# A change to a kernel

A Trainium2 kernel in raw Bass. Each change is traced through the code before it is run; then its result is given, and at the end why.

## The inputs

From the reference program:

~~~python
kernel_name = 'mk_gnn_preln_d1_gnn_r8_ac0864'
_drawn_inputs = setup_inputs
def setup_inputs(seed: int=0):
    np.random.seed(seed)
    _w = jnp.asarray
    def _rec_inputs():
        import jax
        import jax.numpy as jnp
        _gk = jax.random.key(seed)
        x = -0.0005121 + 1.001 * jax.random.normal(jax.random.fold_in(_gk, 1), (12500, 64), jnp.float32)
        src = jax.random.randint(jax.random.fold_in(_gk, 2), (200000,), 0, 12500, jnp.int32)
        dst = jnp.minimum((12500 * jax.random.uniform(jax.random.fold_in(_gk, 3), (200000,)) ** 2.0).astype(jnp.int32), 99999)
        _o = jnp.argsort(dst, stable=True)
        src = src[_o]
        dst = dst[_o]
        return (x, src, dst)
    x, src, dst = _rec_inputs()
    def _L0_gnn_setup():
        import jax, jax.numpy as jnp
        import numpy as np
        N_NODES = 6250
        N_EDGES = 100000
        D_FEAT = 64
        D_HID = 128
        key = jax.random.key(seed)
        k_hid, k_w1, k_w2, k_src, k_dst = jax.random.split(key, 5)
        hid = jax.random.normal(k_hid, (N_NODES, D_FEAT), dtype=jnp.float32)
        W1 = jax.random.normal(k_w1, (2 * D_FEAT, D_HID), dtype=jnp.float32) * (1.0 / np.sqrt(2 * D_FEAT))
        b1 = jnp.zeros((D_HID,), dtype=jnp.float32)
        W2 = jax.random.normal(k_w2, (D_HID, D_FEAT), dtype=jnp.float32) * (1.0 / np.sqrt(D_HID))
        b2 = jnp.zeros((D_FEAT,), dtype=jnp.float32)
        src_idx = jax.random.randint(k_src, (N_EDGES,), 0, N_NODES, dtype=jnp.int64 if jax.config.jax_enable_x64 else jnp.int32)
        dst_idx = jax.random.randint(k_dst, (N_EDGES,), 0, N_NODES, dtype=jnp.int64 if jax.config.jax_enable_x64 else jnp.int32)
        return {'hid': hid, 'W1': W1, 'b1': b1, 'W2': W2, 'b2': b2, 'src_idx': src_idx, 'dst_idx': dst_idx}
    _L0_gnn_all = _L0_gnn_setup()
    _L0_gnn_in = {k: v for k, v in _L0_gnn_all.items() if k in ('W1', 'b1', 'W2', 'b2')}
    del _L0_gnn_all
    return {'x': x, 'src': src, 'dst': dst, 'L0_gnn_W1': _L0_gnn_in['W1'], 'L0_gnn_b1': _L0_gnn_in['b1'], 'L0_gnn_W2': _L0_gnn_in['W2'], 'L0_gnn_b2': _L0_gnn_in['b2']}
def setup_inputs(seed=0):
    import zlib
    import numpy as np
    out = dict(_drawn_inputs(seed))
    spreads = {'L0_gnn_b1': (0.0, 0.1), 'L0_gnn_b2': (0.0, 0.1)}
    factors = {}
    for name, (base, spread) in spreads.items():
        noise = np.random.default_rng([zlib.crc32(name.encode()), seed]).standard_normal(out[name].shape)
        drawn = base * np.exp(spread * noise) if base else spread * noise
        out[name] = jnp.asarray(drawn.astype(out[name].dtype))
    for name, factor in factors.items():
        out[name] = (out[name] * factor).astype(out[name].dtype)
    return out
~~~

## The kernel

This version passes the check below. Parts that the changes do not touch are left out, as marked.

~~~python
from contextlib import ExitStack
import concourse.bass as bass
from concourse import mybir
F32 = mybir.dt.float32
BF16 = mybir.dt.bfloat16
I32 = mybir.dt.int32
ALU = mybir.AluOpType
ACT = mybir.ActivationFunctionType
AX = mybir.AxisListType
NODES, FEAT, HID, EDGES = 12500, 64, 128, 200000
EPS = 1e-5
NP = 125
NT = NODES // NP
PAIRS = NT // 2
SPLIT = 112
UNIT = 4
UNITS = -(-PAIRS // UNIT)
LOADS = (0, 1, 3, 6, 9, UNITS)
STAGES, HS = 4, 2
WIN = 128
QE = 512
QUADS = -(-EDGES // QE)
FULL = EDGES // QE
REST = EDGES - FULL * QE
CHUNKS = -(-EDGES // 128)
QT = -(-QUADS // 128)
RAW, RAW_A = 10, 6
RAW_AFTER = {3: 1, 4: 3, 5: 5, 6: 7, 7: 9, 8: 11, 9: 12}
RING = 36
WINDOWS = 8
MEMBERS = 4
COUNTS = 8
GROUP_SIZES = ((128, 4), (320, 2), (QT * 128, 1))
def groups():
    first, sizes = 0, []
    for to, size in GROUP_SIZES:
        while first < min(to, QUADS):
            sizes.append(range(first, min(first + size, QUADS)))
            first += size
    return sizes
GROUPS = groups()
GROUP = [i for i, quads in enumerate(GROUPS) for _ in quads]
FAR = 255.0
PAD = 65535
MOST = NODES // WIN + 2
ACOLS = 12800
BT = 4
BATCHES = NT // BT
LATE = 4
RISE = NODES / (EDGES / QE) ** 2
def last_quad(b):
    if b == BATCHES - 1:
        return QUADS - 1
    n = 0
    while RISE * max(n + 1 - LATE, 0) ** 2 < BT * NP * (b + 1) + 1:
        n += 1
    return n
MEAN_GROUP = [min(GROUP[last_quad(b)] + 1, len(GROUPS) - 1) for b in range(BATCHES)]
MEAN_AT = [GROUPS[i][-1] + 2 for i in MEAN_GROUP]
assert len(set(MEAN_AT)) == BATCHES
STORES = (0, 4, 8, 12, 16, 20, 23, 24, BATCHES)
def gnn_kernel(nc, x, src, dst, W1, b1, W2, b2, out):
    p_table = nc.dram_tensor("p_table", [NODES, HID], F32).ap()
    q_table = nc.dram_tensor("q_table", [NODES + WIN, HID], F32).ap()
    ctx = ExitStack()
    with ctx:
        def sb(name, shape, dt=F32):
            return ctx.enter_context(nc.sbuf_tensor(name, shape, dt))
        def sem(name):
            return ctx.enter_context(nc.semaphore(name))
        def sems(names):
            return [sem(n) for n in names.split()]
        ident = sb("ident", [128, 128])
        ident16 = sb("ident16", [128, 128], BF16)
        columns = sb("columns", [128, WIN])
        rows_f = sb("rows_f", [128, 1])
        eps = sb("eps", [128, 1])
        zeros = sb("zeros", [128, 128])
        w1 = sb("w1", [128, 2, 2, HID])
# ... lines 80 to 84 left out
        two, diff, var, rstd, shift_n = (sb(n, [NP, NT]) for n in ("two", "diff", "var", "rstd", "shift_n"))
        r_two, r_diff, r_var, r_rstd, r_shift = (
            sb(n, [128, 4 * RAW]) for n in ("r_two", "r_diff", "r_var", "r_rstd", "r_shift"))
        hs = sb("hs", [NP, HS, 2 * UNIT, FEAT])
        most, inverse = sb("most", [NP, 2, BT]), sb("inverse", [NP, 2, BT])
        acc = sb("acc", [128, ACOLS])
        sums = acc[0:FEAT + 1, :]
        count = sb("count", [128, COUNTS])
        sums_u = sb("sums_u", [HID, 2, WIN])
        raw_stats = sums_u[:, :, :].rearrange("p k w -> p (k w)")[:, 0:24 * RAW].rearrange("p (j s) -> p j s", s=6)
        NE = QT * QE
        ZERO_DVE, ZERO_ACT = (2 * NE, 2 * NE + 3800), (2 * NE + 3800, 2 * NE + 6600)
# ... lines 97 to 113 left out
        src_e = sb("src_e", [128, QT * 512], I32)
        rel_e = sb("rel_e", [128, QT * 512])
        rel_q = sb("rel_q", [128, QT, QE], BF16)
        g = sb("g", [128, RING, 4 * HID])
        slots = g[:, :, :].rearrange("p k c -> p (k c)")
        P_AT, UNIT_COLS = RAW * 512, 2 * UNIT * HID
        HT_AT = RING * 512 - PAIRS * NP
        RAW_AT = HT_AT - 4 * RAW * FEAT
        HT_SLOT, RAW_SLOT = HT_AT // 512, RAW_AT // 512
# ... lines 123 to 125 left out
        raw_t = sb("raw_t", [128, 2, 2, 128])
        spans_i = raw_t[0:1, :, :, :].rearrange("o n k e -> o (n k e)").bitcast(I32)
        work = sb("work", [128, STAGES * UNIT_COLS])
        q_stage = [work[0:NP, k * UNIT_COLS:(k + 1) * UNIT_COLS] for k in range(STAGES)]
        qw = work[:, 0:1024].rearrange("p (k h) -> p k h", k=WINDOWS)
        member = work[:, 1024:3072].rearrange("p (k c w) -> p k c w", k=MEMBERS, c=4)
        spreads = [work[:, 3072:3584], work[:, 3584:4096], raw_t[:, :, :, :].rearrange("p n k e -> p (n k e)")]
        windows_of = member[0:1, 1, :, :].rearrange("o c w -> o (c w)").bitcast(I32)
        bank = [ctx.enter_context(nc.psum_tensor(f"bank{i}", [128, 512], F32)) for i in range(8)]
        z_bank, u_bank, row_bank = [bank[0], bank[1], bank[5]], bank[2:4], bank[4]
        o = bank[7][0:NP, WIN:WIN + BT * (FEAT + 1)].rearrange("p (t f) -> p t f", t=BT)
        v_bank = bank[6][0:FEAT + 1, 0:WIN]
        columns_p = bank[7][:, 0:WIN]
        h_bank, rows_bank = bank[0:2], (bank[2:4], bank[4:6])
        idents, consts, pads, w1_zero, eps_there, zeroed, ident16_done, fold_done = sems(
            "idents consts pads w1_zero eps_there zeroed ident16_done fold_done")
        w_in, b1_in, w2_in, b2_in, idx_in, src_in, dst_in, q_pad = sems(
            "w_in b1_in w2_in b2_in idx_in src_in dst_in q_pad")
        x_in = [sem(f"x_in{n}") for n in range(len(LOADS) - 1)]
# ... lines 145 to 152 left out
        src_cast, src_psum, src_table, dst_cast, dst_psum, dst_table, row_table = sems(
            "src_cast src_psum src_table dst_cast dst_psum dst_table row_table")
# ... lines 155 to 157 left out
                "span_psum span_done_i worst_done_i widest_done")
        v_zero, columns_done = sems("v_zero columns_done")
        gathered = [sem(f"gathered{k}") for k in range(RING)]
        window_in = [sem(f"window_in{k}") for k in range(WINDOWS)]
        row_done, spread_done, zq_done, z_done, r_done, u_psum, u_copied, v_psum, v_done = sems(
            "row_done spread_done zq_done z_done r_done u_psum u_copied v_psum v_done")
        o_psum, most_done, inverse_done, mean_done, out_done = sems("o_psum most_done inverse_done mean_done out_done")
        windows_shifted, windows_counted, rows_in, rows_used, w_loaded, m_made, m_turned, m_spread, q_spread, z_made, \
            r_made, counted, u_made, u_moved, v_made, item_done, all_added = sems(
# ... lines 167 to 173 left out
        def pairs(tiles):
            return tiles.rearrange("p (b j) f -> p b (j f)", j=2)
        def columns_of(table, t):
            return table[:, 512 * t:512 * (t + 1)].rearrange("e (q c) -> e c q", c=4)
        def tile_of(b):
            return b[:, :].rearrange("e (c q) -> e c q", c=4)
        def edges_of(table, t):
            if t == 0:
                return table[:, t, :].rearrange("q (e c) -> q c e", c=4)
            return table[:, t, :].rearrange("q (c e) -> q c e", c=4)
        def chunks_of(n):
            return CHUNKS - 4 * n if n == QUADS - 1 else 4
        def unit_pairs(u):
            return min(UNIT, PAIRS - UNIT * u)
        def banks_of(u):
            return -(-unit_pairs(u) // 2)
        def banks_to(u):
            return sum(banks_of(k) for k in range(u))
        def all_out(k):
            return 32 * len(range(k, UNITS, STAGES))
        def slot(n):
            return n % RING
        def rows_landed(n):
            return 64 * (n // RING - (slot(n) < RAW)) + 16 * chunks_of(n)
        def first_nodes(eng, n):
            _, nodes = nc.values_load_multi_w_load_instructions(
                base_i[0:1, n:min(n + 8, QUADS)], engines=[eng.engine], min_val=0, max_val=NODES - 1,
                skip_runtime_bounds_check_because="dst holds nodes")
            return nodes
        def if_one_window(eng, fast, general):
            eng.wait_ge(widest_done, 1)
            most_nodes = eng.value_load(widest[0:1, 0:1], min_val=0, max_val=NODES + WIN)
            with eng.If(most_nodes < WIN):
                fast()
            with eng.Else():
                general()
        def window_start(eng, low_n, j):
            return nc.s_assert_within(eng.snap(low_n + j * WIN), 0, NODES - 1, skip_runtime_bounds_check_because=
                                      "the quad's windows start at or below its largest dst")
        def first_rows_in(eng):
            eng.wait_ge(raw_p_done, RAW)
            for k in range(RAW, RING):
                eng.wait_ge(gathered[k], 64)
        def items(eng, per_quad, per_window, after=None):
# ... lines 218 to 231 left out
        def _(sp):
            def load_edges(what, to, loaded):
                at = (QT - 1) * 128 * QE
                rows = FULL - (QT - 1) * 128
                sp.dma_start(to[:, 0:QT - 1, :],
                             what[0:at].rearrange("(t p e) -> p t e", p=128, e=QE)).then_inc(loaded, 16)
                sp.dma_start(to[0:rows, QT - 1, :],
                             what[at:at + rows * QE].rearrange("(p e) -> p e", e=QE)).then_inc(loaded, 16)
                sp.dma_start(to[rows:rows + 1, QT - 1, 0:REST],
                             what[FULL * QE:EDGES].rearrange("(p e) -> p e", p=1)).then_inc(loaded, 16)
            sp.dma_start(idx_raw[:, :].rearrange("p (n c) -> p n c", c=4),
                         src[0:RAW * QE].rearrange("(n p c) -> p n c", p=128, c=4)).then_inc(idx_in, 16)
            for n, (u, to) in enumerate(zip(LOADS, LOADS[1:])):
                b = slice(UNIT * u, min(UNIT * to, PAIRS))
                tiles = pairs(xs[:, 2 * b.start:2 * b.stop, :])
                sp.dma_start(tiles[0:SPLIT], x_v[0:SPLIT, b, :]).then_inc(x_in[n], 16)
                sp.dma_start(tiles[SPLIT:NP], x_v[SPLIT:NP, b, :]).then_inc(x_in[n], 16)
            sp.wait_ge(pads, 1)
            load_edges(src, src_i, src_in)
            def store_units(table, stage, staged, stored):
                for u in range(UNITS):
                    b = slice(UNIT * u, UNIT * u + unit_pairs(u))
                    rows = stage[u % STAGES].rearrange("p (b h) -> p b h", h=2 * HID)[:, 0:unit_pairs(u), :]
                    sp.wait_ge(staged, banks_to(u + 1))
                    sp.dma_start(table[0:SPLIT, b, :], rows[0:SPLIT]).then_inc(stored[u % STAGES], 16)
                    sp.dma_start(table[SPLIT:NP, b, :], rows[SPLIT:NP]).then_inc(stored[u % STAGES], 16)
            store_units(p_v, p_stage, p_staged, p_out)
            sp.wait_ge(pads, 2)
            load_edges(dst, dst_i, dst_in)
            sp.wait_ge(zeroed, 1)
            sp.dma_start(q_table[NODES:NODES + WIN, :], zeros[0:WIN, :]).then_inc(q_pad, 16)
            store_units(q_v, q_stage, q_staged, q_out)
            for k in range(STAGES):
                sp.wait_ge(q_out[k], all_out(k))
            sp.wait_ge(q_pad, 16)
            sp.wait_ge(windows, 1)
            def store_means(k):
                b, to = STORES[k], STORES[k + 1]
                tiles, s = pairs(xs[:, BT * b:BT * to, :]), slice(BT * b // 2, BT * to // 2)
                sp.wait_ge(mean_done, to)
                sp.dma_start(out_v[0:SPLIT, s, :], tiles[0:SPLIT]).then_inc(out_done, 16)
                sp.dma_start(out_v[SPLIT:NP, s, :], tiles[SPLIT:NP]).then_inc(out_done, 16)
            def fast():
                stores = 0
                for n in range(QUADS):
                    if n % 8 == 0:
                        firsts = first_nodes(sp, n)
                    i = GROUP[n]
                    if n == GROUPS[i][0]:
                        k = i % WINDOWS
                        if i >= WINDOWS:
                            sp.wait_ge(zq_done, GROUPS[i - WINDOWS][-1] + 1)
                        sp.dma_start(qw[:, k, :], q_table[bass.ds(firsts[n % 8], WIN), :]).then_inc(window_in[k], 16)
                    if n == MEAN_AT[STORES[stores + 1] - 1] + WINDOWS + 3:
                        store_means(stores)
                        stores += 1
                while stores < len(STORES) - 1:
                    store_means(stores)
                    stores += 1
            def general():
                def load_general(n, j, m):
                    low_n = sp.value_load(base_i[0:1, bass.ds(n, 1)], min_val=0, max_val=NODES - 1)
                    at = window_start(sp, low_n, j)
                    sp.wait_ge(item_done, m)
                    sp.dma_start(qw[:, 0, :], q_table[bass.ds(at, WIN), :]).then_inc(w_loaded, 16)
                items(sp, None, load_general)
                for k in range(len(STORES) - 1):
                    store_means(k)
            if_one_window(sp, fast, general)
            sp.wait_ge(out_done, 32 * (len(STORES) - 1))
        @block.gpsimd
        def _(pool):
# ... lines 304 to 337 left out
            def fast():
                for n in range(RING, QUADS):
                    gather(n)
            def general():
                first_rows_in(pool)
                pool.wait_ge(src_table, QT)
                for n in range(QUADS):
                    pool.wait_ge(rows_used, n + 1)
                    for j in range(4):
                        nc.gpsimd.indirect_dma_start(
                            out=g[:, 0, j * HID:(j + 1) * HID], out_offset=None, in_=p_table,
                            in_offset=bass.IndirectOffsetOnAxis(ap=src_e[:, 4 * n + j:4 * n + j + 1], axis=0))\
                            .then_inc(rows_in, 16)
# ... lines 351 to 354 left out
        def _(act):
# ... lines 356 to 365 left out
            def no_sums(at, to):
                nc.scalar.copy(sums[:, at:to], zeros[0:FEAT + 1, 0:1].to_broadcast([FEAT + 1, to - at]))\
                    .then_inc(v_zero, 1)
            no_sums(*ZERO_ACT)
            act.wait_ge(eps_there, 1)
            def root_of(n, rows, to):
                act.wait_ge(m2_done, n + 1)
                nc.scalar.activation(to, to, ACT.Sqrt, bias=eps[0:rows, :], scale=1.0 / FEAT).then_inc(std_done, 1)
            def load_root(n):
                s = slice(2 * UNIT * LOADS[n], min(2 * UNIT * LOADS[n + 1], NT))
                root_of(n, NP, var[:, s])
            def ht_of(u):
                b = slice(UNIT * u, UNIT * u + unit_pairs(u))
                act.wait_ge(ht_psum, u + 1)
                nc.scalar.activation(ht[:, b, :], h_bank[u % 2][:, 0:NP * unit_pairs(u)]
                                     .rearrange("p (b n) -> p b n", n=NP), ACT.Relu).then_inc(ht_done, 1)
            def p_of(u):
                act.wait_ge(p_psum, u + 1)
                if u >= STAGES:
                    act.wait_ge(p_out[u % STAGES], 32 * (u // STAGES))
                for m in range(banks_of(u)):
                    nc.scalar.copy(p_stage[u % STAGES][:, 512 * m:512 * (m + 1)],
                                   rows_bank[u % 2][m][0:NP, :]).then_inc(p_staged, 1)
            def src_of(t, b):
                act.wait_ge(src_psum, t + 1)
                nc.scalar.copy(columns_of(src_e, t), tile_of(b)).then_inc(src_table, 1)
# ... lines 392 to 401 left out
            def raw_h_of(n):
                act.wait_ge(shift_done, len(LOADS) + (n >= RAW_A))
                for j in range(4 * n, 4 * n + 4):
                    last = nc.scalar.activation(raw_h[:, j, :], raw_h[:, j, :], ACT.Relu,
                                                bias=r_shift[:, j:j + 1], scale=r_rstd[:, j:j + 1])
                last.then_inc(raw_h_done, 1)
            def raw_t_of(n):
                act.wait_ge(raw_psum, n + 1)
                if n >= 2:
                    act.wait_ge(raw_p_psum, n - 1)
                nc.scalar.copy(raw_t[:, n % 2, :, :],
                               h_bank[n % 2][:, 0:256].rearrange("p (k e) -> p k e", k=2)).then_inc(raw_turned, 1)
            def raw_p_of(n):
                act.wait_ge(raw_p_psum, n + 1)
                nc.scalar.copy(g[:, n, :], bank[6 + n % 2][:, :]).then_inc(raw_p_done, 1)
# ... lines 417 to 428 left out
            act.wait_ge(dst_psum, QT)
            act.wait_ge(row_table, QT)
            no_sums(0, 2 * NE)
            def relu(n):
                w = HID * chunks_of(n)
                act.wait_ge(z_done, n + 1)
                nc.scalar.activation(g[:, slot(n), 0:w], g[:, slot(n), 0:w], ACT.Relu).then_inc(r_done, 1)
            def copy_sums(i):
                act.wait_ge(u_psum, GROUPS[i][-1] + 1)
                nc.scalar.copy(sums_u[:, i % 2, :], u_bank[i % 2][:, 0:WIN]).then_inc(u_copied, 1)
            def fast():
                for n in range(QUADS + 1):
                    if n < QUADS:
                        relu(n)
                    if n >= 1 and n - 1 == GROUPS[GROUP[n - 1]][-1]:
                        copy_sums(GROUP[n - 1])
            def general():
                first_rows_in(act)
                def window_general(n, j, m):
                    act.wait_ge(m_turned, m)
                    nc.scalar.copy(spreads[0], row_bank[:, :]).then_inc(m_spread, 1)
                    act.wait_ge(z_made, m)
                    nc.scalar.activation(g[:, 2, :], g[:, 1, :], ACT.Relu).then_inc(r_made, 1)
                    act.wait_ge(u_made, m)
                    nc.scalar.copy(sums_u[:, 0, :], u_bank[0][:, 0:WIN]).then_inc(u_moved, 1)
                items(act, None, window_general)
            if_one_window(act, fast, general)
        @block.vector
        def _(dve):
            nc.vector.memset(src_i[:, QT - 1, :], 0).then_inc(pads, 1)
            nc.vector.memset(w1[:, :, :, :], 0.0).then_inc(w1_zero, 1)
            nc.vector.memset(dst_i[:, QT - 1, :], PAD).then_inc(pads, 1)
            nc.vector.memset(eps[:, :], EPS).then_inc(eps_there, 1)
            nc.vector.memset(zeros[:, :], 0.0).then_inc(zeroed, 1)
            dve.wait_ge(idents, 2)
            nc.vector.tensor_copy(fold[:, :], ident[0:FEAT + 1, 0:FEAT + 1]).then_inc(fold_done, 1)
            nc.vector.tensor_copy(ident16[:, :], ident[:, :]).then_inc(ident16_done, 1)
            nc.vector.memset(sums[:, ZERO_DVE[0]:ZERO_DVE[1]], 0.0).then_inc(v_zero, 1)
            def squares_of(n, st, a_two, a_diff, a_var):
                dve.wait_ge(stats_done, n + 1)
                nc.vector.tensor_tensor(a_two, st[:, :, 1], st[:, :, 4], ALU.add).then_inc(two_done, 1)
                nc.vector.tensor_tensor(a_diff, st[:, :, 1], st[:, :, 4], ALU.subtract).then_inc(diff_done, 1)
                nc.vector.tensor_tensor(a_var, st[:, :, 2], st[:, :, 5], ALU.add).then_inc(var_done, 1)
                dve.wait_ge(diff_done, n + 1)
                nc.vector.scalar_tensor_tensor(a_diff, a_diff, 16.0, a_diff, ALU.mult, ALU.mult).then_inc(sq_done, 1)
                dve.wait_ge(var_done, n + 1)
                dve.wait_ge(sq_done, n + 1)
                nc.vector.tensor_tensor(a_var, a_var, a_diff, ALU.add).then_inc(m2_done, 1)
            def scales_of(n, a_two, a_std, a_rstd, a_shift):
                dve.wait_ge(std_done, n + 1)
                nc.vector.reciprocal(a_rstd, a_std).then_inc(rstd_done, 1)
                dve.wait_ge(rstd_done, n + 1)
                dve.wait_ge(two_done, n + 1)
                nc.vector.scalar_tensor_tensor(a_shift, a_two, -0.5, a_rstd, ALU.mult, ALU.mult).then_inc(shift_done, 1)
            def load_tiles(n):
                return slice(2 * UNIT * LOADS[n], min(2 * UNIT * LOADS[n + 1], NT))
            def load_stats(n):
                s = load_tiles(n)
                dve.wait_ge(x_in[n], 32)
                for t in range(s.start, s.stop):
                    last = nc.vector.bn_stats(stats[:, t, :], xs[:, t, :])
                last.then_inc(stats_done, 1)
                squares_of(n, stats[:, s, :], two[:, s], diff[:, s], var[:, s])
            def load_scales(n):
                s = load_tiles(n)
                scales_of(n, two[:, s], var[:, s], rstd[:, s], shift_n[:, s])
            def normalise(u):
                load = max(n for n in range(len(LOADS) - 1) if LOADS[n] <= u)
                dve.wait_ge(shift_done, load + 1)
                if u >= HS:
                    dve.wait_ge(ht_psum, u - HS + 1)
                for i in range(2 * unit_pairs(u)):
                    t = 2 * UNIT * u + i
                    last = nc.vector.tensor_scalar(hs[:, u % HS, i, :], xs[:, t, :], rstd[:, t:t + 1],
                                                   shift_n[:, t:t + 1], ALU.mult, ALU.add)
                last.then_inc(h_done, 1)
# ... lines 505 to 515 left out
            def raw_scales(n, at, to):
                dve.wait_ge(raw_in[at > 0], 64 * (to - at))
                for j in range(4 * at, 4 * to):
                    last = nc.vector.bn_stats(raw_stats[:, j, :], raw_h[:, j, :])
                last.then_inc(stats_done, 1)
                s = slice(4 * at, 4 * to)
                squares_of(n, raw_stats[:, s, :], r_two[:, s], r_diff[:, s], r_var[:, s])
                scales_of(n, r_two[:, s], r_var[:, s], r_rstd[:, s], r_shift[:, s])
            def q_of(u):
                dve.wait_ge(q_psum, u + 1)
                if u >= STAGES:
                    dve.wait_ge(q_out[u % STAGES], 32 * (u // STAGES))
                for m in range(banks_of(u)):
                    nc.vector.tensor_tensor(q_stage[u % STAGES][:, 512 * m:512 * (m + 1)]
                                            .rearrange("p (t h) -> p t h", h=HID),
                                            rows_bank[(UNITS + u) % 2][m][0:NP, :].rearrange("p (t h) -> p t h", h=HID),
                                            b1_all[:, :].unsqueeze(1).to_broadcast([NP, 4, HID]),
                                            ALU.add).then_inc(q_staged, 1)
# ... lines 534 to 542 left out
            dve.wait_ge(dst_cast, 1)
            nc.vector.tensor_reduce(low[:, :], dst_f[:, :, :], AX.X, ALU.min).then_inc(low_done, 1)
            nc.vector.tensor_reduce(high[:, 0:QT - 1], dst_f[:, 0:QT - 1, :], AX.X, ALU.max).then_inc(high_done, 1)
            nc.vector.scalar_tensor_tensor(real[:, :], dst_f[:, QT - 1, :], float(PAD), dst_f[:, QT - 1, :],
                                           ALU.is_lt, ALU.mult).then_inc(real_done, 1)
            dve.wait_ge(real_done, 1)
            nc.vector.tensor_reduce(high[:, QT - 1:QT], real[:, :], AX.X, ALU.max).then_inc(high_done, 1)
            dve.wait_ge(consts, 3)
            for t in range(QT):
                nc.vector.tensor_scalar(limit[:, t:t + 1], rows_f[:, :], float(128 * t - LATE), 0.0,
                                        ALU.add, ALU.max).then_inc(limit_done, 1)
            dve.wait_ge(limit_done, QT)
            nc.vector.scalar_tensor_tensor(limit[:, :], limit[:, :], RISE, limit[:, :],
# ... lines 556 to 562 left out
            for k, (to, size) in enumerate(GROUP_SIZES):
                shape = [128, (to - first) // size, size]
                quads, lows = base[:, first:to].rearrange("p (k j) -> p k j", j=size), real[:, first:first + shape[1]]
                nc.vector.tensor_reduce(lows, bank[0][:, first:to].rearrange("p (k j) -> p k j", j=size), AX.X, ALU.min)                    .then_inc(lows_done, 1)
                dve.wait_ge(lows_done, k + 1)
                nc.vector.tensor_copy(quads, lows.unsqueeze(2).to_broadcast(shape)).then_inc(base_done, 1)
                first = to
            dve.wait_ge(base_done, len(GROUP_SIZES))
# ... lines 571 to 577 left out
            nc.vector.scalar_tensor_tensor(worst[:, :], early[:, :], float(WIN), span[:, :],
                                           ALU.mult, ALU.add).then_inc(worst_done, 1)
            for t in range(QT):
                nc.vector.tensor_scalar(rel_q[:, t, :].rearrange("q (c e) -> q c e", c=4), edges_of(dst_f, t),
                                        low_group[:, t:t + 1], FAR, ALU.subtract, ALU.min).then_inc(row_table, 1)
            dve.wait_ge(span_psum, 2)
            nc.vector.tensor_copy(worst_i[:, :], bank[2][0:1, :]).then_inc(worst_done_i, 1)
            dve.wait_ge(worst_done_i, 1)
            nc.vector.tensor_reduce(widest[:, :], worst_i[:, 0:QUADS], AX.X, ALU.max).then_inc(widest_done, 1)
            nc.vector.tensor_copy(spans_i[:, :], bank[1][0:1, :]).then_inc(span_done_i, 1)
            nc.vector.tensor_copy(base_i[:, :], base[0:1, :]).then_inc(windows, 1)
            for t in range(QT):
# ... lines 590 to 596 left out
                dve.wait_ge(q_out[k], all_out(k))
            def spread_of(n):
                w = 128 * chunks_of(n)
                dve.wait_ge(row_done, n + 1)
                nc.vector.tensor_scalar(spreads[n % 3][:, 0:w], row_bank[:, 0:w], rows_f[:, :], 0.0,
                                        ALU.is_equal, ALU.add, accum_out=count[:, n % COUNTS:n % COUNTS + 1])\
                    .then_inc(spread_done, 1)
            def members_of(n):
                if n >= MEMBERS:
                    dve.wait_ge(u_psum, n - MEMBERS + 1)
                nc.vector.tensor_tensor(member[:, n % MEMBERS, :, :],
                                        columns_p.unsqueeze(1).to_broadcast([128, 4, WIN]),
                                        rel_e[:, 4 * n:4 * n + 4].unsqueeze(2).to_broadcast([128, 4, WIN]),
                                        ALU.is_equal)
            def add_rows(n):
                w = HID * chunks_of(n)
                rows_n = g[:, slot(n), 0:w]
                dve.wait_ge(zq_done, n + 1)
                if n < RAW:
                    dve.wait_ge(raw_p_done, n + 1)
                else:
                    dve.wait_ge(gathered[slot(n)], rows_landed(n))
                nc.vector.tensor_tensor(rows_n, z_bank[n % 3][:, 0:w], rows_n, ALU.add).then_inc(z_done, 1)
            def add_sums(i, at):
                v = sums[:, bass.ds(at, WIN)]
                dve.wait_ge(v_psum, i + 1)
                nc.vector.tensor_tensor(v, v, v_bank, ALU.add).then_inc(v_done, 1)
            def means(b):
                k = b % 2
                dve.wait_ge(o_psum, b + 1)
                if b >= 2:
                    dve.wait_ge(mean_done, b - 1)
                nc.vector.tensor_scalar(most[:, k, :], o[:, :, FEAT], 1.0, None, ALU.max).then_inc(most_done, 1)
                dve.wait_ge(most_done, b + 1)
                nc.vector.reciprocal(inverse[:, k, :], most[:, k, :]).then_inc(inverse_done, 1)
# ... lines 632 to 635 left out
                                                          xs[:, t, :], ALU.mult, ALU.add)
                last.then_inc(mean_done, 1)
            def fast():
                spread_of(0)
                spread_of(1)
                dve.wait_ge(dst_table, QT)
                dve.wait_ge(columns_done, 1)
                dve.wait_ge(windows, 1)
                members_of(0)
                dve.wait_ge(v_zero, 4)
                for n in range(QUADS + 4):
                    if n + 2 < QUADS:
                        spread_of(n + 2)
                    if n < QUADS:
                        add_rows(n)
                    if n + 1 < QUADS:
                        if n - 1 in MEAN_AT:
                            dve.wait_ge(o_psum, MEAN_AT.index(n - 1) + 1)
                        members_of(n + 1)
                    if 2 <= n < QUADS + 2:
                        if (n - 2) % 8 == 0:
                            firsts = first_nodes(dve, n - 2)
                        i = GROUP[n - 2]
                        if n - 2 == GROUPS[i][-1]:
                            add_sums(i, firsts[GROUPS[i][0] % 8])
                    for b in range(BATCHES):
                        if MEAN_AT[b] + 1 == n:
                            means(b)
# ... lines 664 to 675 left out
                def window_general(n, j, m):
                    low_n = dve.value_load(base_i[0:1, bass.ds(n, 1)], min_val=0, max_val=NODES - 1)
                    at = window_start(dve, low_n, j)
                    v = sums[:, bass.ds(at, WIN)]
                    gathers = dve.to_reg((n + 1) * 64)
                    dve.wait_ge(item_done, m)
                    for k in range(4):
                        last = nc.vector.tensor_scalar(member[:, 0, k, :], columns[:, :], shift[:, bass.ds(j, 1)],
                                                       rel_e[:, bass.ds(n * 4 + k, 1)], ALU.add, ALU.is_equal)
                    last.then_inc(m_made, 1)
                    dve.wait_ge(m_spread, m)
                    nc.vector.tensor_reduce(count[:, 0:1], spreads[0], AX.X, ALU.add).then_inc(counted, 1)
                    dve.wait_ge(q_spread, m)
                    dve.wait_ge(rows_in, gathers)
                    nc.vector.tensor_tensor(g[:, 1, :], z_bank[0][:, :], g[:, 0, :], ALU.add).then_inc(z_made, 1)
                    dve.wait_ge(v_made, m)
                    nc.vector.tensor_tensor(v, v, v_bank, ALU.add).then_inc(item_done, 1)
                def quad_done(n):
                    dve.sem_inc(rows_used, 1)
# ... lines 695 to 700 left out
        def _(pe):
            def turn_edges(table, t, to, psum):
                e = edges_of(table, t)
                for c in range(4):
                    last = nc.tensor.transpose(to[:, 128 * c:128 * (c + 1)], e[:, c, :], ident[:, :])
                last.then_inc(psum, 1)
            def transpose_h(u):
                pe.wait_ge(h_done, u + 1)
                if u >= 2:
                    pe.wait_ge(ht_done, u - 1)
                for i in range(unit_pairs(u)):
                    last = nc.tensor.transpose(h_bank[u % 2][:, NP * i:NP * (i + 1)],
                                               hs[:, u % HS, 2 * i:2 * i + 2, :].rearrange("p t f -> p (t f)"),
                                               ident[0:NP, 0:NP])
                last.then_inc(ht_psum, 1)
            def products(u, half, psum, to):
                for i in range(unit_pairs(u)):
                    last = nc.tensor.matmul(to[i // 2][0:NP, 2 * HID * (i % 2):2 * HID * (i % 2 + 1)],
                                            ht[:, UNIT * u + i, :], w1[:, :, half, :], start=True, stop=True)
                last.then_inc(psum, 1)
# ... lines 721 to 734 left out
            def products_q(u):
                pe.wait_ge(p_staged, banks_to(min(UNITS, UNITS - 1 + u)))
                if u >= 2:
                    pe.wait_ge(q_staged, banks_to(u - 1))
                products(u, 1, q_psum, rows_bank[(UNITS + u) % 2])
# ... lines 740 to 750 left out
            def products_raw(n):
                pe.wait_ge(raw_turned, n + 1)
                if n < 2:
                    pe.wait_ge(src_table, 1)
                else:
                    pe.wait_ge(raw_p_done, n - 1)
                for k in range(2):
                    last = nc.tensor.matmul(bank[6 + n % 2][:, 256 * k:256 * (k + 1)], raw_t[:, n % 2, k, :],
                                            w1[:, :, 0, :], start=True, stop=True)
                last.then_inc(raw_p_psum, 1)
# ... lines 761 to 794 left out
                turn_edges(dst_f, t, bank[t % 2], dst_psum)
            pe.wait_ge(w2_in, 16)
            pe.wait_ge(b2_in, 16)
            pe.wait_ge(row_table, QT)
            pe.wait_ge(ident16_done, 1)
            pe.wait_ge(dst_table, QT)
            pe.wait_ge(src_table, QT)
            pe.wait_ge(worst_done_i, 1)
            def broadcast_rows(n):
                w = 128 * chunks_of(n)
                if n:
                    pe.wait_ge(spread_done, n)
                nc.tensor.matmul(row_bank[:, 0:w], ident16[:, n % 128:n % 128 + 1].to_broadcast([128, 128]),
                                 rel_q[:, n // 128, 0:w], start=True, stop=True).then_inc(row_done, 1)
            def spread_q(n):
                pe.wait_ge(spread_done, n + 1)
                i = GROUP[n]
                if n == GROUPS[i][0]:
                    pe.wait_ge(window_in[i % WINDOWS], 16 * (i // WINDOWS + 1))
                for c in range(chunks_of(n)):
                    last = nc.tensor.matmul(z_bank[n % 3][:, HID * c:HID * (c + 1)],
                                            spreads[n % 3][:, 128 * c:128 * (c + 1)], qw[:, i % WINDOWS, :],
                                            start=True, stop=True)
                last.then_inc(zq_done, 1)
            def sum_edges(n):
                i = GROUP[n]
                pe.wait_ge(r_done, n + 1)
                for c in range(chunks_of(n)):
                    last = nc.tensor.matmul(u_bank[i % 2][:, 0:WIN], g[:, slot(n), HID * c:HID * (c + 1)],
                                            member[:, n % MEMBERS, c, :], start=n == GROUPS[i][0] and c == 0,
                                            stop=n == GROUPS[i][-1] and c == chunks_of(n) - 1)
                last.then_inc(u_psum, 1)
            def turn_counts(quads):
                for n in quads:
                    nc.tensor.matmul(v_bank[FEAT:FEAT + 1, :], count[:, n % COUNTS:n % COUNTS + 1], ident[:, :],
                                     start=n == quads[0], stop=n == quads[-1])
            def times_w2(i):
                if i:
                    pe.wait_ge(v_done, i)
                turn_counts(GROUPS[i])
                pe.wait_ge(u_copied, i + 1)
                nc.tensor.matmul(v_bank[0:FEAT, :], w2[:, :], sums_u[:, i % 2, :],
                                 start=True, stop=True).then_inc(v_psum, 1)
            def turn_sums(b):
                if b:
                    pe.wait_ge(mean_done, b)
                for i in range(BT):
                    t = BT * b + i
                    first = 2 * NP * (t // 2) + t % 2
                    last = nc.tensor.matmul(o[:, i, :], sums[:, first:first + 2 * NP - 1:2], fold[:, :],
                                            start=True, stop=True)
                last.then_inc(o_psum, 1)
            def fast():
                broadcast_rows(0)
                broadcast_rows(1)
                spread_q(0)
                for n in range(QUADS + 3):
                    if n + 2 < QUADS:
                        broadcast_rows(n + 2)
                    if n + 1 < QUADS:
                        spread_q(n + 1)
                    if 2 <= n < QUADS + 2 and n - 2 == GROUPS[GROUP[n - 2]][-1]:
                        times_w2(GROUP[n - 2])
                    if 1 <= n <= QUADS:
                        sum_edges(n - 1)
                    for b in range(BATCHES):
                        if MEAN_AT[b] == n:
                            pe.wait_ge(v_done, MEAN_GROUP[b] + 1)
                            turn_sums(b)
            def general():
                def window_general(n, j, m):
                    loads = pe.to_reg(m * 16)
                    pe.wait_ge(m_made, m)
                    for c in range(4):
                        last = nc.tensor.transpose(row_bank[:, 128 * c:128 * (c + 1)], member[:, 0, c, :], ident[:, :])
                    last.then_inc(m_turned, 1)
                    pe.wait_ge(m_spread, m)
                    pe.wait_ge(w_loaded, loads)
                    for c in range(4):
                        last = nc.tensor.matmul(z_bank[0][:, HID * c:HID * (c + 1)], spreads[0][:, 128 * c:128 * (c + 1)],
                                                qw[:, 0, :], start=True, stop=True)
                    last.then_inc(q_spread, 1)
                    pe.wait_ge(r_made, m)
                    for c in range(4):
                        last = nc.tensor.matmul(u_bank[0][:, 0:WIN], g[:, 2, HID * c:HID * (c + 1)], member[:, 0, c, :],
                                                start=c == 0, stop=c == 3)
                    last.then_inc(u_made, 1)
                    pe.wait_ge(counted, m)
                    turn_counts(range(1))
                    pe.wait_ge(u_moved, m)
                    nc.tensor.matmul(v_bank[0:FEAT, :], w2[:, :], sums_u[:, 0, :],
                                     start=True, stop=True).then_inc(v_made, 1)
                items(pe, None, window_general)
                pe.wait_ge(all_added, 1)
# ... lines 889 to 891 left out
_INS = ["x", "src", "dst", "L0_gnn_W1", "L0_gnn_b1", "L0_gnn_W2", "L0_gnn_b2"]
def kernel(**inputs):
# ... lines 894 to 899 left out
    for name in _INS:
        a = _np.ascontiguousarray(inputs[name])
        arrays[f"in_{name}_dram"] = a
        args.append(nc.dram_tensor(f"in_{name}_dram", a.shape, _mybir.dt.from_np(a.dtype), kind="ExternalInput").ap())
    out = nc.dram_tensor("out_0_dram", [NODES, FEAT], F32, kind="ExternalOutput").ap()
# ... lines 905 to 908 left out
~~~

## The check

Each version is built for the chip and then run in the instruction-level simulator with its race detector on. The run must end, and the outputs must be finite and agree with the reference within bounds. A version can fail by a data race, a semaphore race, a deadlock, NaN or inf, wrong values, a read of memory that it has not written, or a refusal by the build. The simulator fills memory that was never written with NaN and refuses most reads of bytes that still belong to an earlier tile.

## Change 1, to the kernel above

~~~diff
--- before.py
+++ after.py
@@ -29,7 +29,7 @@
 RING = 36
 WINDOWS = 8
 MEMBERS = 4
-COUNTS = 8
+COUNTS = 16
 GROUP_SIZES = ((128, 4), (320, 2), (QT * 128, 1))
 def groups():
     first, sizes = 0, []
@@ -62,6 +62,7 @@
 def gnn_kernel(nc, x, src, dst, W1, b1, W2, b2, out):
     p_table = nc.dram_tensor("p_table", [NODES, HID], F32).ap()
     q_table = nc.dram_tensor("q_table", [NODES + WIN, HID], F32).ap()
+    rel_table = nc.dram_tensor("rel_table", [QT * 128, QE], BF16).ap()
     ctx = ExitStack()
     with ctx:
         def sb(name, shape, dt=F32):
@@ -71,7 +72,6 @@
         def sems(names):
             return [sem(n) for n in names.split()]
         ident = sb("ident", [128, 128])
-        ident16 = sb("ident16", [128, 128], BF16)
         columns = sb("columns", [128, WIN])
         rows_f = sb("rows_f", [128, 1])
         eps = sb("eps", [128, 1])
@@ -85,7 +85,8 @@
         two, diff, var, rstd, shift_n = (sb(n, [NP, NT]) for n in ("two", "diff", "var", "rstd", "shift_n"))
         r_two, r_diff, r_var, r_rstd, r_shift = (
             sb(n, [128, 4 * RAW]) for n in ("r_two", "r_diff", "r_var", "r_rstd", "r_shift"))
-        hs = sb("hs", [NP, HS, 2 * UNIT, FEAT])
+        rows_b = sb("rows_b", [128, 4 * QE], BF16)
+        hs = rows_b[0:NP, :].bitcast(F32).rearrange("p (k t f) -> p k t f", k=HS, f=FEAT)
         most, inverse = sb("most", [NP, 2, BT]), sb("inverse", [NP, 2, BT])
         acc = sb("acc", [128, ACOLS])
         sums = acc[0:FEAT + 1, :]
@@ -114,6 +115,7 @@
         src_e = sb("src_e", [128, QT * 512], I32)
         rel_e = sb("rel_e", [128, QT * 512])
         rel_q = sb("rel_q", [128, QT, QE], BF16)
+        rows_of = [rel_q[:, :, :].rearrange("p t e -> p (t e)"), rows_b[:, :]]
         g = sb("g", [128, RING, 4 * HID])
         slots = g[:, :, :].rearrange("p k c -> p (k c)")
         P_AT, UNIT_COLS = RAW * 512, 2 * UNIT * HID
@@ -129,16 +131,17 @@
         q_stage = [work[0:NP, k * UNIT_COLS:(k + 1) * UNIT_COLS] for k in range(STAGES)]
         qw = work[:, 0:1024].rearrange("p (k h) -> p k h", k=WINDOWS)
         member = work[:, 1024:3072].rearrange("p (k c w) -> p k c w", k=MEMBERS, c=4)
-        spreads = [work[:, 3072:3584], work[:, 3584:4096], raw_t[:, :, :, :].rearrange("p n k e -> p (n k e)")]
+        spreads = [work[:, 3072:3584], work[:, 3584:4096], raw_t[:, :, :, :].rearrange("p n k e -> p (n k e)"),
+                   w1[:, :, :, :].rearrange("p a b h -> p (a b h)")]
         windows_of = member[0:1, 1, :, :].rearrange("o c w -> o (c w)").bitcast(I32)
         bank = [ctx.enter_context(nc.psum_tensor(f"bank{i}", [128, 512], F32)) for i in range(8)]
-        z_bank, u_bank, row_bank = [bank[0], bank[1], bank[5]], bank[2:4], bank[4]
+        z_bank, u_bank, turn_bank = [bank[0], bank[1], bank[4], bank[5]], bank[2:4], bank[4]
         o = bank[7][0:NP, WIN:WIN + BT * (FEAT + 1)].rearrange("p (t f) -> p t f", t=BT)
         v_bank = bank[6][0:FEAT + 1, 0:WIN]
         columns_p = bank[7][:, 0:WIN]
         h_bank, rows_bank = bank[0:2], (bank[2:4], bank[4:6])
-        idents, consts, pads, w1_zero, eps_there, zeroed, ident16_done, fold_done = sems(
-            "idents consts pads w1_zero eps_there zeroed ident16_done fold_done")
+        idents, consts, pads, w1_zero, eps_there, zeroed, fold_done = sems(
+            "idents consts pads w1_zero eps_there zeroed fold_done")
         w_in, b1_in, w2_in, b2_in, idx_in, src_in, dst_in, q_pad = sems(
             "w_in b1_in w2_in b2_in idx_in src_in dst_in q_pad")
         x_in = [sem(f"x_in{n}") for n in range(len(LOADS) - 1)]
@@ -158,9 +161,11 @@
                 "span_psum span_done_i worst_done_i widest_done")
         v_zero, columns_done = sems("v_zero columns_done")
         gathered = [sem(f"gathered{k}") for k in range(RING)]
+        rel_out = sem("rel_out")
+        rows_there = [sem(f"rows_there{k}") for k in range(2)]
         window_in = [sem(f"window_in{k}") for k in range(WINDOWS)]
-        row_done, spread_done, zq_done, z_done, r_done, u_psum, u_copied, v_psum, v_done = sems(
-            "row_done spread_done zq_done z_done r_done u_psum u_copied v_psum v_done")
+        spread_done, zq_done, z_done, r_done, u_psum, u_copied, v_psum, v_done = sems(
+            "spread_done zq_done z_done r_done u_psum u_copied v_psum v_done")
         o_psum, most_done, inverse_done, mean_done, out_done = sems("o_psum most_done inverse_done mean_done out_done")
         windows_shifted, windows_counted, rows_in, rows_used, w_loaded, m_made, m_turned, m_spread, q_spread, z_made, \
             r_made, counted, u_made, u_moved, v_made, item_done, all_added = sems(
@@ -261,6 +266,8 @@
             sp.wait_ge(zeroed, 1)
             sp.dma_start(q_table[NODES:NODES + WIN, :], zeros[0:WIN, :]).then_inc(q_pad, 16)
             store_units(q_v, q_stage, q_staged, q_out)
+            sp.wait_ge(row_table, QT)
+            sp.dma_start(rel_table.rearrange("(t q) e -> q t e", q=128), rel_q[:, :, :]).then_inc(rel_out, 16)
             for k in range(STAGES):
                 sp.wait_ge(q_out[k], all_out(k))
             sp.wait_ge(q_pad, 16)
@@ -271,9 +278,17 @@
                 sp.wait_ge(mean_done, to)
                 sp.dma_start(out_v[0:SPLIT, s, :], tiles[0:SPLIT]).then_inc(out_done, 16)
                 sp.dma_start(out_v[SPLIT:NP, s, :], tiles[SPLIT:NP]).then_inc(out_done, 16)
+            def load_rows(j):
+                if j >= 2:
+                    sp.wait_ge(spread_done, 4 * (j - 1))
+                sp.dma_start(rows_of[j % 2], rel_table[4 * j:4 * j + 4, :].rearrange("(o q) e -> o (q e)", o=1)
+                             .to_broadcast([128, 4 * QE])).then_inc(rows_there[j % 2], 16)
             def fast():
                 stores = 0
+                sp.wait_ge(rel_out, 16)
                 for n in range(QUADS):
+                    if n % 4 == 0:
+                        load_rows(n // 4)
                     if n % 8 == 0:
                         firsts = first_nodes(sp, n)
                     i = GROUP[n]
@@ -446,7 +461,7 @@
                 first_rows_in(act)
                 def window_general(n, j, m):
                     act.wait_ge(m_turned, m)
-                    nc.scalar.copy(spreads[0], row_bank[:, :]).then_inc(m_spread, 1)
+                    nc.scalar.copy(spreads[0], turn_bank[:, :]).then_inc(m_spread, 1)
                     act.wait_ge(z_made, m)
                     nc.scalar.activation(g[:, 2, :], g[:, 1, :], ACT.Relu).then_inc(r_made, 1)
                     act.wait_ge(u_made, m)
@@ -462,7 +477,6 @@
             nc.vector.memset(zeros[:, :], 0.0).then_inc(zeroed, 1)
             dve.wait_ge(idents, 2)
             nc.vector.tensor_copy(fold[:, :], ident[0:FEAT + 1, 0:FEAT + 1]).then_inc(fold_done, 1)
-            nc.vector.tensor_copy(ident16[:, :], ident[:, :]).then_inc(ident16_done, 1)
             nc.vector.memset(sums[:, ZERO_DVE[0]:ZERO_DVE[1]], 0.0).then_inc(v_zero, 1)
             def squares_of(n, st, a_two, a_diff, a_var):
                 dve.wait_ge(stats_done, n + 1)
@@ -563,7 +577,8 @@
             for k, (to, size) in enumerate(GROUP_SIZES):
                 shape = [128, (to - first) // size, size]
                 quads, lows = base[:, first:to].rearrange("p (k j) -> p k j", j=size), real[:, first:first + shape[1]]
-                nc.vector.tensor_reduce(lows, bank[0][:, first:to].rearrange("p (k j) -> p k j", j=size), AX.X, ALU.min)                    .then_inc(lows_done, 1)
+                nc.vector.tensor_reduce(lows, bank[0][:, first:to].rearrange("p (k j) -> p k j", j=size), AX.X, ALU.min)\
+                    .then_inc(lows_done, 1)
                 dve.wait_ge(lows_done, k + 1)
                 nc.vector.tensor_copy(quads, lows.unsqueeze(2).to_broadcast(shape)).then_inc(base_done, 1)
                 first = to
@@ -597,8 +612,10 @@
                 dve.wait_ge(q_out[k], all_out(k))
             def spread_of(n):
                 w = 128 * chunks_of(n)
-                dve.wait_ge(row_done, n + 1)
-                nc.vector.tensor_scalar(spreads[n % 3][:, 0:w], row_bank[:, 0:w], rows_f[:, :], 0.0,
+                if n % 4 == 0:
+                    dve.wait_ge(rows_there[n // 4 % 2], 16 * (n // 8 + 1))
+                row = QE * (n % 4)
+                nc.vector.tensor_scalar(spreads[n % 4][:, 0:w], rows_of[n // 4 % 2][:, row:row + w], rows_f[:, :], 0.0,
                                         ALU.is_equal, ALU.add, accum_out=count[:, n % COUNTS:n % COUNTS + 1])\
                     .then_inc(spread_done, 1)
             def members_of(n):
@@ -616,7 +633,7 @@
                     dve.wait_ge(raw_p_done, n + 1)
                 else:
                     dve.wait_ge(gathered[slot(n)], rows_landed(n))
-                nc.vector.tensor_tensor(rows_n, z_bank[n % 3][:, 0:w], rows_n, ALU.add).then_inc(z_done, 1)
+                nc.vector.tensor_tensor(rows_n, z_bank[n % 4][:, 0:w], rows_n, ALU.add).then_inc(z_done, 1)
             def add_sums(i, at):
                 v = sums[:, bass.ds(at, WIN)]
                 dve.wait_ge(v_psum, i + 1)
@@ -636,16 +653,16 @@
                                                           xs[:, t, :], ALU.mult, ALU.add)
                 last.then_inc(mean_done, 1)
             def fast():
-                spread_of(0)
-                spread_of(1)
+                for n in range(3):
+                    spread_of(n)
                 dve.wait_ge(dst_table, QT)
                 dve.wait_ge(columns_done, 1)
                 dve.wait_ge(windows, 1)
                 members_of(0)
                 dve.wait_ge(v_zero, 4)
                 for n in range(QUADS + 4):
-                    if n + 2 < QUADS:
-                        spread_of(n + 2)
+                    if n + 3 < QUADS:
+                        spread_of(n + 3)
                     if n < QUADS:
                         add_rows(n)
                     if n + 1 < QUADS:
@@ -795,25 +812,17 @@
                 turn_edges(dst_f, t, bank[t % 2], dst_psum)
             pe.wait_ge(w2_in, 16)
             pe.wait_ge(b2_in, 16)
-            pe.wait_ge(row_table, QT)
-            pe.wait_ge(ident16_done, 1)
             pe.wait_ge(dst_table, QT)
             pe.wait_ge(src_table, QT)
             pe.wait_ge(worst_done_i, 1)
-            def broadcast_rows(n):
-                w = 128 * chunks_of(n)
-                if n:
-                    pe.wait_ge(spread_done, n)
-                nc.tensor.matmul(row_bank[:, 0:w], ident16[:, n % 128:n % 128 + 1].to_broadcast([128, 128]),
-                                 rel_q[:, n // 128, 0:w], start=True, stop=True).then_inc(row_done, 1)
             def spread_q(n):
                 pe.wait_ge(spread_done, n + 1)
                 i = GROUP[n]
                 if n == GROUPS[i][0]:
                     pe.wait_ge(window_in[i % WINDOWS], 16 * (i // WINDOWS + 1))
                 for c in range(chunks_of(n)):
-                    last = nc.tensor.matmul(z_bank[n % 3][:, HID * c:HID * (c + 1)],
-                                            spreads[n % 3][:, 128 * c:128 * (c + 1)], qw[:, i % WINDOWS, :],
+                    last = nc.tensor.matmul(z_bank[n % 4][:, HID * c:HID * (c + 1)],
+                                            spreads[n % 4][:, 128 * c:128 * (c + 1)], qw[:, i % WINDOWS, :],
                                             start=True, stop=True)
                 last.then_inc(zq_done, 1)
             def sum_edges(n):
@@ -845,14 +854,11 @@
                                             start=True, stop=True)
                 last.then_inc(o_psum, 1)
             def fast():
-                broadcast_rows(0)
-                broadcast_rows(1)
                 spread_q(0)
+                spread_q(1)
                 for n in range(QUADS + 3):
                     if n + 2 < QUADS:
-                        broadcast_rows(n + 2)
-                    if n + 1 < QUADS:
-                        spread_q(n + 1)
+                        spread_q(n + 2)
                     if 2 <= n < QUADS + 2 and n - 2 == GROUPS[GROUP[n - 2]][-1]:
                         times_w2(GROUP[n - 2])
                     if 1 <= n <= QUADS:
@@ -866,7 +872,7 @@
                     loads = pe.to_reg(m * 16)
                     pe.wait_ge(m_made, m)
                     for c in range(4):
-                        last = nc.tensor.transpose(row_bank[:, 128 * c:128 * (c + 1)], member[:, 0, c, :], ident[:, :])
+                        last = nc.tensor.transpose(turn_bank[:, 128 * c:128 * (c + 1)], member[:, 0, c, :], ident[:, :])
                     last.then_inc(m_turned, 1)
                     pe.wait_ge(m_spread, m)
                     pe.wait_ge(w_loaded, loads)
~~~

### Trace

1. Hunks in order.
- `COUNTS` goes 8 to 16, so `count` grows 32 bytes per partition.
- `rel_table`, a new DRAM tensor of 512 x 512 bf16, is added.
- `ident16` goes, with its copy and `ident16_done`.
- `hs` becomes an fp32 view of the new bf16 tile `rows_b`.
- `rows_of` names `rel_q` flattened, and `rows_b`.
- `spreads` gains a fourth buffer over `w1`. `z_bank` becomes banks 0, 1, 4, 5, and `row_bank` becomes `turn_bank`.
- `row_done` goes; `rel_out` and `rows_there[0..1]` come.
- SP stores `rel_q` to `rel_table` and reloads four quads at a time, broadcast to 128 partitions.
- DVE `spread_of` reads SBUF instead of bank 4 and runs three quads ahead. A line continuation is reformatted.
- PE loses `broadcast_rows` and the `row_table` and `ident16_done` waits, and runs `spread_q` two ahead.

2. Sizes. `QUADS` = 391 and `QT` = 4, so `rel_q` flattens to 2048 bf16, 4096 bytes. `rows_b` is the same size. The old `hs` held 2 x 8 x 64 fp32, also 4096 bytes, and the view splits 1024 fp32 as k=2, t=8, f=64, which matches. SBUF falls by 256 - 32 = 224 bytes per partition. Space closes.

3. Is every byte of `rel_table` written and indexed alike? `rel_q[:, t, :]` is written for each t on all 128 partitions. The store uses `"(t q) e -> q t e"`, so quad n lands in row n. `load_rows(j)` takes rows 4j to 4j+3, and `spread_of(n)` takes offset `QE * (n % 4)`. Quad 0 uses row 0, quad 201 row 1 of j=50, and quad 390 row 2 of j=97, columns 1024 to 1407 (three chunks). Row 391 exists, because dst's last tile was filled with `PAD`. The order within a row is the (c e) order the old matmul used. Values match too: the old path already carried the bf16 numbers, and integers to 255 are exact there.

4. Does the reload overwrite `rel_q` too soon? SP waits `row_table` at QT before storing, and `sp.wait_ge(rel_out, 16)` precedes `load_rows(0)`. The Trainium skill's DMA page says only the full 16 means the data has landed, and the DMA increments by exactly that. This orders both the DRAM write before its read and the `rel_q` read before its overwrite.

5. `load_rows(1)` overwrites `rows_b`, which is `hs`. The last `hs` readers are the PE transposes for unit 12, signalled by `ht_psum`. ACT copies from there into `ht`, which `products` multiplies. Then `q_psum`, DVE's `q_staged` and SP's store follow. SP waits every `q_out` before `fast`, so the chain reaches those transposes.

6. Buffer reuse in `rows_of`. `load_rows(j)` waits `spread_done` at 4(j-1): for j=2 that is 4, so quads 0 to 3 are read. For j=97 it is 384, so quads to 383, the last of load 95, are read. Could two loads on one `rows_there` be in flight together? Load j+2 waits on spreads that themselves waited for load j, so no. DVE waits 16 * (n // 8 + 1): quad 0 waits 16, quad 8 waits 32, and quad 388 (j=97, index 1) waits 784, the 49th load on that semaphore. Counts agree.

7. Removing `row_done` takes away DVE's ordering behind PE. Which writes leaned on it? `spread_of(0)` and `(1)` write `work` 3072 to 4095, which is `q_stage[3]`; DVE waits all `q_out` first. `spread_of(2)` writes `raw_t`, read by `products_raw`, and now runs before the loop. `spread_of(3)` writes `w1`, read by `products_raw` and `products_q`.

8. For `w1` against `products_q`: `q_of` waits `q_psum` for each unit on DVE before any spread. For `raw_t` and `w1` against `products_raw`: DVE has already passed `span_psum` at 2, after which it writes `spans_i`, partition 0 of `raw_t`. The PE placement of the span instructions is left out. However, the unchanged version, which the race detector accepts, makes that write of `raw_t` with no `row_done` before it, so the PE reads of `raw_t` must be ordered before that point. The same `products_raw` instructions read `w1`, so both new writes are covered. `spans_i` itself is destroyed only in `fast`, as it was by the earlier third spread buffer.

9. The spread ring of 4. `spread_of(n)` runs in DVE iteration n-3, and its slot was last read by `spread_q(n-4)`. Iteration n-4's `add_rows(n-4)` waited `zq_done` at n-3. For n=4, iteration 1 follows `add_rows(0)`; for n=390, iteration 387 follows `add_rows(386)`. Ordered.

10. The PSUM ring of 4. `spread_q(n)` writes `z_bank[n % 4]`, and the previous reader is `add_rows(n-4)`. PE waits `spread_done` at n+1, posted by an instruction DVE issues after `add_rows(n-4)`; the Trainium skill's VectorE page gives strict queue order, with the next op not starting until the pipe empties. First use of bank 4 is `spread_q(2)`, behind `spread_done` 3, which follows every `q_of` read of banks 4 and 5. `spread_q(1)` writes bank 1 behind `spread_done` 2, which follows the `spans_i` copy out of bank 1. ACT's copies of the p banks were awaited through `p_staged`. No two engines meet in a bank.

11. `count` with 16 columns. Quad 4i's column is rewritten by `spread_of(4i+16)`, in DVE iteration 4i+13. `add_sums(i)`, in iteration 4i+5, waits `v_psum` i+1, posted after `turn_counts`. For groups of 2 or 1 the margin is larger still. With 8 columns the rewrite would come at the start of iteration 4i+5, so the enlargement matters.

12. Deadlock? DVE iteration n needs load (n+3)//4, issued when SP reaches at most n+3. SP's blocks before that are: `zq_done` for eight groups back (quad n-8 at the tightest), `spread_done` for quad 4j-5, and `store_means` at MEAN_AT + 11, needing DVE iteration MEAN_AT + 1, which asks for rows only to MEAN_AT + 4. Each points backwards. PE iteration n needs spread n+2, issued in DVE iteration n-1, whose `add_rows(n-1)` needs `spread_q(n-1)` from PE iteration n-3. In iteration n, `members_of(n+1)` needs `sum_edges(n-3)`, in PE iteration n-2. At a mean, PE iteration M waits `v_done` from DVE iteration M, and DVE waits `o_psum` only in M+1. No cycle.

13. SP's new `row_table` wait follows all q stores and the dst load, which are what DVE needs to get there. PE's dropped `row_table` wait is implied by `spread_done`, since the rows travel through SP.

14. Operand legality. `spread_of` reads a bf16 SBUF tile with an fp32 pointer scalar and writes fp32 SBUF; all start at partition 0. The DMA source repeats, which is allowed, and the destination names each element once. The bf16 to fp32 bitcast covers a contiguous even row. Parts of `general`, `gather`, `items`, `kernel`, `means` and `turn_raw` are left out and are not guessed at.

15. No fault was found. The riskiest new access is `spread_of(2)` and `spread_of(3)` writing `raw_t` and `w1` without a PE wait of their own. `dve.wait_ge(span_psum, 2)` together with `q_of`'s `dve.wait_ge(q_psum, u + 1)` closes it. The forecast is that the version passes.

Verdict before the run: it passes the check (chance of passing: 86 in 100).

### Result

The version passed the check. It also gave the right result on a Trainium2 chip.

## Why change 1 passed

A near version failed with a data race:

~~~text
RaceCondition: Single-core race (core 0)
READ(count) without proper synchronization with prior op WRITE(count) which is DVE instruction #379, but this READ is only synchronized with DVE instructions through #376.
[cut]
~~~

From that version to this one:

~~~diff
--- before.py
+++ after.py
@@ -30,5 +30,5 @@
 WINDOWS = 8
 MEMBERS = 4
-COUNTS = 8
+COUNTS = 16
 GROUP_SIZES = ((128, 4), (320, 2), (QT * 128, 1))
 def groups():
~~~

The weak place was `count`. `turn_counts` on PE reads columns `n % COUNTS`, and the change moves DVE's writer from `spread_of(n + 2)` to `spread_of(n + 3)`. Take a group of four, quads 4i to 4i+3. PE reads its columns in iteration 4i+5; DVE waits on that work only in `add_sums(i)`, in its own iteration 4i+5.

With `COUNTS = 8`, `spread_of(4i+8)` rewrites quad 4i's column at the head of DVE iteration 4i+5, before the `v_psum` wait. Nothing makes it follow the read. The message shows this: `READ(count)` ordered only through #376, write at #379. The pair is likely `turn_counts` against `spread_of(4i+8)`: PE's last wait covers `spread_of(4i+7)`, then come `add_rows(4i+4)`, `members_of(4i+5)` and the write, three instructions on.

With `COUNTS = 16` the rewrite is `spread_of(4i+16)` in iteration 4i+13, eight iterations after the wait. The original kernel also had 8 columns, but looked two quads ahead: the rewrite fell in iteration 4i+6, after `add_sums(i)`. Groups of two and one would be safe even at 8.

The deciding rule comes from the code and the message: a column may be rewritten only after a wait that follows its PE read.

The trace in hindsight. The forecast was right. Step 11 decided it: it placed the eight-column rewrite at "the start of iteration 4i+5" and saw that "the enlargement matters", as the near run shows. Step 10 is overstated: "the next op not starting until the pipe empties"; the VectorE page adds that a next op that is not held starts earlier, and the strict queue order is stated on the PSUM and TensorE pages, not there. The ordering there passed the detector. The other counts recompute. Step 8 rested on PE lines left out and on the earlier version's pass to order `raw_t` and `w1`; this run, with its race detector, found no fault there.

To carry over. When a producer is moved one step further ahead, recount every ring it writes, side outputs such as `accum_out` columns included, against the wait that follows the last reader of the slot.
